# A change to a kernel

A Trainium2 kernel in raw Bass. Each change is traced through the code before it is run; then its result is given, and at the end why.

## The inputs

From the reference program:

~~~python
kernel_name = 'mk_vit_tower_d1_tok_img256_94b556'
~~~

The reference program's inputs, by name, type and shape:

~~~text
x: float32 [8, 3, 512, 512]
L0_tok_Wp: float32 [768, 256]
L0_tok_bp: float32 [256]
L0_tok_W1: float32 [2, 256]
L0_tok_b1: float32 [256]
L0_tok_W2: float32 [256, 256]
L0_tok_b2: float32 [256]
L0_attn_ln_gamma: float32 [256]
L0_attn_ln_beta: float32 [256]
L0_attn_W_qkv: float32 [768, 256]
L0_attn_W_gate: float32 [256, 256]
L0_attn_b_gate: float32 [256]
L0_attn_W_final: float32 [256, 256]
L0_attn_b_final: float32 [256]
L0_ffn_W1: float32 [256, 1024]
L0_ffn_b1: float32 [1024]
L0_ffn_Wg: float32 [1024, 8]
L0_ffn_bg: float32 [8]
L0_ffn_Wd: float32 [8, 1024, 256]
L0_ffn_bd: float32 [8, 256]
~~~

## The kernel

This version passes the check below. Parts that the changes do not touch are left out, as marked.

~~~python
from contextlib import ExitStack
import concourse.bass as bass
from concourse import mybir
F32 = mybir.dt.float32
F32R = mybir.dt.float32r
I32 = mybir.dt.int32
ALU = mybir.AluOpType
ACT = mybir.ActivationFunctionType
AX_X = mybir.AxisListType.X
P = 128
IMAGES = 8
TOKENS = 1024
TILES = TOKENS // P
ALL_TILES = IMAGES * TILES
D = 256
DC = D // P
KC = 3 * 16 * 16 // P
HALF = TOKENS // 2
HEADS, HD = 8, 32
GROUPS = HEADS // 4
STEPS = HEADS * TILES
HID = 1024
HC = HID // P
EXPERTS = 8
SLOTS = ALL_TILES + EXPERTS
GROUP = 2
SORT_GROUPS = SLOTS // GROUP
WD_BUFFERS = 4
WD_PIECES = 2 * EXPERTS
G_STEPS = STEPS // GROUPS
PR = 8
SR = 2
O_BANK, SPARE = 4, 6
EPS = 1e-5
SCALE = float(HD) ** -0.5
def vit_layer_kernel(nc, x, w_patch, pos_in, pos_w1, pos_w2, pos_bias, ln_gamma, ln_beta, w_qk, w_v,
                     w_gate, b_gate, w_final, b_final, w_ffn1, b_ffn1, w_router, b_router, w_down,
                     b_down, identity, pick_in, upper, rank, slot_start, column, token_id, out):
    xn_rows = nc.dram_tensor("xn_rows", (ALL_TILES * P, D), F32).ap()
    h_rows = nc.dram_tensor("h_rows", (ALL_TILES * P, D), F32).ap()
    h_view = h_rows.rearrange("(b t p) d -> b p t d", b=IMAGES, t=TILES)
    xn_view = xn_rows.rearrange("(b t p) d -> b p t d", b=IMAGES, t=TILES)
    out_rows = out.rearrange("b t d -> (b t) d")
    with ExitStack() as ctx:
        def sem(name):
            return ctx.enter_context(nc.semaphore(name))
        def tensor(stack, name, shape, dt=F32):
            return stack.enter_context(nc.sbuf_tensor(name, shape, dt))
        ps = ctx.enter_context(nc.psum_tensor("ps", [P, 8, 512], F32))
        ident = tensor(ctx, "ident", [P, P])
        wf1 = tensor(ctx, "wf1", [P, 2, DC, HID], F32R)
        bf1 = tensor(ctx, "bf1", [P, HC])
        ones = tensor(ctx, "ones", [P, P])
        logits = tensor(ctx, "logits", [P, ALL_TILES, EXPERTS])
        up = tensor(ctx, "up", [P, P])
        rnk = tensor(ctx, "rnk", [P, EXPERTS])
        brt = tensor(ctx, "brt", [P, EXPERTS])
        sst = tensor(ctx, "sst", [P, SLOTS])
        tid = tensor(ctx, "tid", [P, ALL_TILES])
        col = tensor(ctx, "col", [P, P])
        sa = ExitStack()
        wp = tensor(sa, "wp", [P, KC, D])
        wqk = tensor(sa, "wqk", [P, DC, 2 * D])
        wv = tensor(sa, "wv", [P, DC, D])
        wg = tensor(sa, "wg", [P, DC, D])
# ... lines 66 to 99 left out
        lt = tensor(rear, "lt", [P, 4, HALF])[:, 0, :]
        ht = tensor(rear, "ht", [P, HC, HALF])
        rear.close()
        posin = pr[0:3, 0, :]
        posw1 = pr[0:3, 1, 0:D]
        sa.close()
        sc = ExitStack()
        slot_prob = tensor(sc, "slot_prob", [P, SLOTS])
        slot_from = tensor(sc, "slot_from", [P, SLOTS], I32)
        slot_to = tensor(sc, "slot_to", [P, SLOTS], I32)
        slot_expert = tensor(sc, "slot_expert", [P, SLOTS], I32)
        wd = tensor(sc, "wd", [P, 2, EXPERTS, HC, D], F32R)
        bd = tensor(sc, "bd", [1, EXPERTS, D])
        sb = ExitStack()
        prob = tensor(sb, "prob", [P, ALL_TILES])
        place_i = tensor(sb, "place_i", [P, ALL_TILES], I32)
        low_f = tensor(sb, "low_f", [P, ALL_TILES])
        high_f = tensor(sb, "high_f", [P, ALL_TILES])
        row_hot = tensor(sb, "row_hot", [P, 2, 8, P])
        slot_val = tensor(sb, "slot_val", [P, 2, 8, 2, SLOTS])
        ee = tensor(sb, "ee", [P, ALL_TILES, EXPERTS])
        oh = tensor(sb, "oh", [P, ALL_TILES, EXPERTS])
        tot = tensor(sb, "tot", [P, ALL_TILES, EXPERTS])
        run = tensor(sb, "run", [P, ALL_TILES, EXPERTS])
        red = tensor(sb, "red", [P, 4, ALL_TILES])
        onesf = tensor(sb, "onesf", [P, ALL_TILES])
        cnt_i = tensor(sb, "cnt_i", [P, 2, EXPERTS], I32)
        cnt = tensor(sb, "cnt", [P, 3, EXPERTS])
        slot_f = tensor(sb, "slot_f", [P, 2, SLOTS])
        place_f = tensor(sb, "place_f", [P, ALL_TILES])
        low_i = tensor(sb, "low_i", [P, ALL_TILES], I32)
        wd_raw = tensor(sb, "wd_raw", [P, WD_BUFFERS, HC // 2, D])
        sb.close()
        idx = tensor(sc, "idx", [P, 2, GROUP], I32)
        xg = tensor(sc, "xg", [P, 2, GROUP, D])
        xgt = tensor(sc, "xgt", [P, 2, 2, DC, GROUP * P], F32R)
        hraw = tensor(sc, "hraw", [P, 2, GROUP * P])
        hg = tensor(sc, "hg", [P, 2, 2, HC, GROUP * P], F32R)
        back = tensor(sc, "back", [P, 2, GROUP], I32)
        pcol = tensor(sc, "pcol", [P, 2, GROUP])
        hr = tensor(sc, "hr", [P, 2, GROUP, D])
        sc.close()
        S = {}
        for name in ("consts setup pos_in pos_mm pos_relu pos_mm2 pos_done x_in0 x_in1 emb_mm emb_h "
                     "stats1 stats2 stats3 var1 var2 var3 eps1 eps2 eps3 rstd1 rstd2 rstd3 pow_ready "
                     "a_ready n_ready xn_ready tr_mm tr_read h_sum ha_ready qk_mm qk_hi qk_lo v_mm v_read "
                     "g_mm g_exp g_one g_ready stack0 stack1 score_mm max_done exp_done rinv_done vs_ready "
                     "pv_mm og_ready fin_mm fin_h h_out xn_out xt_mm xt_high xt_read ff_mm ff_act lg_mm lt_ready "
                     "lg2_mm lg_done bd_in wd_in0 wd_in1 wd_in2 wd_in3 wd_high wd_low chain r_exp r_oh r_mm slots_ready hot_ready val_ready sort_mm "
                     "idx_ready xg_in0 xg_in1 gt_mm gt_high gt_read wf1_high gf_mm gf_act hid_high hid_low "
                     "y_mm y_ready y_out0 y_out1 slots_in back_idx hr_in0 hr_in1 pcol_ready").split():
            S[name] = sem(name)
        def both(name):
            return S[name + "0"], S[name + "1"]
        x_in, stacked = both("x_in"), both("stack")
        xg_in, y_out, hr_in = (both(k) for k in ("xg_in", "y_out", "hr_in"))
        wd_in = [S[f"wd_in{i}"] for i in range(WD_BUFFERS)]
        FULL = 16 * GROUP
        def wd_piece(part, m):
            return wd[:, part].rearrange("p e k d -> p (e k) d")[:, bass.ds(m * (HC // 2), HC // 2), :]
        posr = nt
        posw2 = at[:, 0, 0:DC * D].rearrange("p (c d) -> p c d", c=DC)
        posbias = at[0:2, 1, 0:D]
        wf1_in = a[:].rearrange("p (c t) d -> p c (t d)", c=DC)
        N_CONSTS = 20
        def wait(eng, name, value):
            if not isinstance(value, int) or value > 0:
                eng.wait_ge(S[name] if isinstance(name, str) else name, value)
        def hold(eng, name, value):
            if not isinstance(value, int):
                value = eng.to_reg(value)
                eng.wait_ge(S["setup"], 1)
            wait(eng, name, value)
        def over_images(eng, body):
            body(0, 0, False, True)
            with eng.Fori(0, (IMAGES - 2) // 2) as j:
                body(j * 2 + 1, 1, True, True)
                body(j * 2 + 2, 0, True, True)
            body(IMAGES - 1, (IMAGES - 1) % 2, True, False)
        def over_groups(eng, body):
            body(0, 0)
            body(1, 1)
            with eng.Fori(1, SORT_GROUPS // 2) as j:
                body(j * 2, 0)
                body(j * 2 + 1, 1)
        def over_pairs(eng, count, body):
            body(0)
            with eng.Fori(1, count) as j:
                body(j)
        QK1_AT = {m: divmod(m, 2) for m in range(8)}
        EMBED_AT = {8 + m: divmod(m, 3) for m in range(24)}
        TURN_AT = {G_STEPS + 3 + j: j for j in range(8)}
# ... lines 192 to 194 left out
        NORM_AT = {2 + t: t for t in range(TILES)}
        INVERT_AT = {11 + 2 * q: q for q in range(8)}
        SCALE_AT = {4 * i + 4: i for i in range(15) if i != 7}
        WEIGH_AT = {k: [(i, j) for i in range(15) if i != 7 for j in range(4)
# ... lines 199 to 202 left out
        def _(sp):
            for dst, src in ((posin, pos_in), (posw1, pos_w1), (posw2, pos_w2), (posbias, pos_bias)):
                sp.dma_start(dst, src).then_inc(S["pos_in"], 16)
            for dst, src in ((wp[:], w_patch), (ident[:], identity), (vecs[:, 0, :], ln_gamma),
                             (vecs[:, 1, :], ln_beta), (vecs[:, 2, :], b_gate), (wqk[:], w_qk), (wv[:], w_v),
# ... lines 208 to 210 left out
                             (col[:], column)):
                sp.dma_start(dst, src).then_inc(S["consts"], 16)
            def load_tile(b, t):
                sp.dma_start(xt[:, t % 2], x[b, t]).then_inc(x_in[t % 2], 16)
            def load_rest(b):
                for t in range(2, TILES):
                    hold(sp, "emb_mm", b * TILES + t - 1)
                    load_tile(b, t)
            def load_stack(b, g):
                hold(sp, "qk_lo", b * 8 + 4 * (g + 1))
                hold(sp, "score_mm", b * STEPS + g * G_STEPS)
                for hh in range(4):
                    for r in range(3):
                        src = slice(32 * hh, 32 * hh + 32)
                        dst = slice(32 * r, 32 * r + 32)
                        sp.dma_start(stq[dst, hh, :].bitcast(F32), qk[src, 0, r % 2, :].bitcast(F32)
                                     ).then_inc(stacked[g], 16)
                        sp.dma_start(stk[dst, hh, :].bitcast(F32), qk[src, 1, r // 2, :].bitcast(F32)
                                     ).then_inc(stacked[g], 16)
# ... lines 230 to 232 left out
            def image(b, par, before, after):
                load_stack(b, 0)
                if after:
                    for t in range(2):
                        hold(sp, "emb_mm", b * TILES + 7 + t)
                        load_tile(b + 1, t)
                    load_rest(b + 1)
                load_stack(b, 1)
            over_images(sp, image)
            sp.wait_ge(S["lg_done"], 2 * IMAGES)
            sp.wait_ge(S["h_out"], 16 * IMAGES)
            sp.wait_ge(S["xn_out"], 16 * IMAGES)
            sp.dma_start(bd[:], b_down).then_inc(S["bd_in"], 16)
            def load_down(j):
                for i in range(WD_BUFFERS):
                    hold(sp, "wd_low", j * WD_BUFFERS + i + 1 - WD_BUFFERS)
                    sp.dma_start(wd_raw[:, i], w_down[j * WD_BUFFERS + i]).then_inc(wd_in[i], 16)
            over_pairs(sp, WD_PIECES // WD_BUFFERS, load_down)
            for i in range(2):
                sp.wait_ge(y_out[i], 16 * GROUP * (SORT_GROUPS // 2))
        @block.gpsimd
        def _(pool):
            nc.gpsimd.memset(half_neg[:], -0.5).then_inc(S["pow_ready"], 1)
            pool.wait_ge(S["pow_ready"], 1)
            def root(ln, b):
                hold(pool, f"var{ln}", b + 1)
                nc.gpsimd.tensor_scalar(vare[:, ln - 1], mv[:, ln - 1, :, 1], EPS, None, ALU.add
                                        ).then_inc(S[f"eps{ln}"], 1)
                wait(pool, f"eps{ln}", b + 1)
                nc.gpsimd.tensor_tensor(rstd[:, ln - 1], vare[:, ln - 1], half_neg[:], ALU.pow
                                        ).then_inc(S[f"rstd{ln}"], 1)
            def front(b, par):
                root(1, b)
                root(2, b)
                h = hres[:, par]
                hold(pool, "n_ready", b + 1)
                nc.gpsimd.tensor_tensor(h, h, a[:], ALU.add).then_inc(S["h_sum"], 1)
                wait(pool, "h_sum", b + 1)
                nc.gpsimd.tensor_tensor(h, h, bfin[:, None, :].broadcast_to([P, TILES, D]), ALU.add
                                        ).then_inc(S["ha_ready"], 1)
            def add_one(b):
                for j in range(4):
                    piece = gate[:, j // 2, (j % 2) * HALF:(j % 2 + 1) * HALF]
                    hold(pool, "g_exp", b * 4 + j + 1)
                    nc.gpsimd.tensor_scalar(piece, piece, 1.0, None, ALU.add).then_inc(S["g_one"], 1)
            def store_rear(b, par):
                hold(pool, "fin_h", b * 4 + 4)
                nc.gpsimd.dma_start(h_view[b], hres[:, par]).then_inc(S["h_out"], 16)
                hold(pool, "xn_ready", b + 1)
                nc.gpsimd.dma_start(xn_view[b], n[:]).then_inc(S["xn_out"], 16)
            front(0, 0)
            def image(b, par, before, after):
                if before:
                    root(3, b - 1)
                add_one(b)
                if before:
                    store_rear(b - 1, 1 - par)
                if after:
                    front(b + 1, 1 - par)
            over_images(pool, image)
            root(3, IMAGES - 1)
            store_rear(IMAGES - 1, (IMAGES - 1) % 2)
            def split_down(j):
                for i in range(WD_BUFFERS):
                    m = j * WD_BUFFERS + i
                    hold(pool, "wd_high", m + 1)
                    nc.gpsimd.tensor_tensor(wd_piece(1, m), wd_raw[:, i], wd_piece(0, m).bitcast(F32), ALU.subtract
                                            ).then_inc(S["wd_low"], 1)
            over_pairs(pool, WD_PIECES // WD_BUFFERS, split_down)
            pool.wait_ge(S["slots_in"], 1)
            pool.wait_ge(S["h_out"], 16 * IMAGES)
            pool.wait_ge(S["xn_out"], 16 * IMAGES)
            def gather_rows(g, i):
                hold(pool, "gt_mm", g * 2 - 2)
                hold(pool, hr_in[i], (g - i) * (FULL // 2))
                nc.gpsimd.tensor_copy(idx[:, i], slot_from[:, bass.ds(g * GROUP, GROUP)]).then_inc(S["idx_ready"], 1)
                hold(pool, "idx_ready", g + 1)
                for t in range(GROUP):
                    nc.gpsimd.indirect_dma_start(
                        xg[:, i, t, :], None, xn_rows,
                        bass.IndirectOffsetOnAxis(idx[:, i, t:t + 1], 0)).then_inc(xg_in[i], 16)
            def scatter_rows(g, i):
                hold(pool, "y_ready", g * 2 + 2)
                hold(pool, y_out[i], (g - i) * (FULL // 2))
                nc.gpsimd.tensor_copy(back[:, i], slot_to[:, bass.ds(g * GROUP, GROUP)]).then_inc(S["back_idx"], 1)
                hold(pool, "back_idx", g + 1)
                for t in range(GROUP):
                    nc.gpsimd.indirect_dma_start(
                        out_rows, bass.IndirectOffsetOnAxis(back[:, i, t:t + 1], 0), hr[:, i, t, :], None,
                        bounds_check=ALL_TILES * P - 1, oob_is_err=False).then_inc(y_out[i], 16)
            def gather_stream(g, i):
                hold(pool, y_out[i], (g - i) * (FULL // 2))
                for t in range(GROUP):
                    nc.gpsimd.indirect_dma_start(
                        hr[:, i, t, :], None, h_rows,
                        bass.IndirectOffsetOnAxis(idx[:, i, t:t + 1], 0)).then_inc(hr_in[i], 16)
            def turn(g, i):
                gather_rows(g + 1, 1 - i)
                scatter_rows(g - 2, i)
                gather_stream(g, i)
# ... lines 333 to 348 left out
        def _(pe):
            mm = nc.tensor.matmul
            def spare(j):
                return ps[:, SPARE + j % 2, :]
            pe.wait_ge(S["pos_in"], 16 * 4)
            for c in range(DC):
                for hf in range(2):
                    mm(ps[:, 2 * c + hf, :], posw1[:, c * P:(c + 1) * P], posin[:, hf * HALF:(hf + 1) * HALF],
                       start=True, stop=True).then_inc(S["pos_mm"], 1)
            pe.wait_ge(S["pos_relu"], 4)
            pe.wait_ge(S["setup"], 1)
            for t in range(TILES):
                o = ps[:, 4 + t // 2, (t % 2) * D:(t % 2 + 1) * D]
                for c in range(DC):
                    mm(o, posr[:, c, t * P:(t + 1) * P], posw2[:, c, :], start=(c == 0), stop=False, skip_group_check=True)
                mm(o, ones[0:2, :], posbias, start=False, stop=True, skip_group_check=True).then_inc(S["pos_mm2"], 1)
            pe.wait_ge(S["pos_done"], 4)
            def embed(b, t, part):
                if part == 0:
                    wait(pe, x_in[t % 2], b * 64 + 16 * (t // 2 + 1))
                    if t >= 2:
                        wait(pe, "emb_h", b * TILES + t - 1)
                for k in range(2 * part, 2 * part + 2):
                    last = mm(spare(t)[:, 0:D], xt[:, t % 2, k, :], wp[:, k, :], start=(k == 0), stop=(k == KC - 1))
                if part == 2:
                    last.then_inc(S["emb_mm"], 1)
            def turn(b, j):
                hf, w = j // 4, j % 4
                wait(pe, "n_ready", b + 1)
                if j >= 2:
                    wait(pe, "tr_read", b * 8 + j - 1)
                src, c = (n, a)[w // 2], w % 2
                for t in range(4):
                    last = nc.tensor.transpose(spare(j)[:, t * P:(t + 1) * P],
                                               src[:, 4 * hf + t, c * P:(c + 1) * P], ident[:])
                last.then_inc(S["tr_mm"], 1)
            def project(b, g, j, c):
                hf, w = j // 2, j % 2
                if j >= 2 and c == 0:
                    wait(pe, "qk_lo", b * 8 + 4 * g + j - 1)
                last = mm(spare(j), wqk[:, c, w * D + g * P:w * D + (g + 1) * P],
                          nt[:, c, hf * HALF:(hf + 1) * HALF], start=(c == 0), stop=(c == DC - 1))
                if c == DC - 1:
                    last.then_inc(S["qk_mm"], 1)
            def score(b, k):
                g, i, hh = k // G_STEPS, (k % G_STEPS) // 4, k % 4
                if k % G_STEPS == 0:
                    wait(pe, stacked[g], (b * 24 + 24) * 16)
                if k >= SR:
                    wait(pe, "exp_done", b * STEPS + k - SR + 1)
                for j in range(2):
                    last = mm(ps[:, 2 * (k % SR) + j, :], stq[:, hh, i * P:(i + 1) * P],
                              stk[:, hh, j * 512:(j + 1) * 512], start=True, stop=True)
                last.then_inc(S["score_mm"], 1)
# ... lines 403 to 425 left out
            def gates(b, c2, hf):
                for c in range(DC):
                    last = mm(spare(hf), wg[:, c, c2 * P:(c2 + 1) * P],
                              at[:, c, hf * HALF:(hf + 1) * HALF], start=(c == 0), stop=(c == DC - 1))
                last.then_inc(S["g_mm"], 1)
# ... lines 431 to 442 left out
            def norm_turn(b, exps):
                wait(pe, "xn_ready", b + 1)
                for j in range(4):
                    hf, c = j // 2, j % 2
                    if j % 2 == 0:
                        wait(pe, "exp_done", exps - 1 + j // 2)
                    for t in range(4):
                        last = nc.tensor.transpose(ps[:, j, t * P:(t + 1) * P],
                                                   n[:, 4 * hf + t, c * P:(c + 1) * P], ident[:])
                    last.then_inc(S["xt_mm"], 1)
            def hidden(b, hf, k, bank):
                half = slice(hf * HALF, (hf + 1) * HALF)
                for c in range(DC):
                    w_high, w_low = wf1[:, 0, c, k * P:(k + 1) * P], wf1[:, 1, c, k * P:(k + 1) * P]
                    mm(spare(bank), w_high, nt_high[:, c, half], start=(c == 0), stop=False)
                    mm(spare(bank), w_high, nt_low[:, c, half], start=False, stop=False)
                    last = mm(spare(bank), w_low, nt_high[:, c, half], start=False, stop=(c == DC - 1))
                last.then_inc(S["ff_mm"], 1)
            def partial_logits(b, hf, bank):
                wait(pe, "ff_act", b * 16 + 8 * hf + 8)
                for k in range(HC):
                    cg = 32 * (k % 4)
                    last = mm(spare(bank)[cg:cg + 32, :], wr[:, k, :], ht[:, k, :], start=(k < 4), stop=(k >= 4))
                last.then_inc(S["lg_mm"], 1)
            def turn_logits(b, hf, bank):
                wait(pe, "lt_ready", b * 2 + hf + 1)
                for t in range(4):
                    last = mm(spare(bank)[:, t * EXPERTS:(t + 1) * EXPERTS], lt[:, t * P:(t + 1) * P], pick[:],
                              start=True, stop=True)
                last.then_inc(S["lg2_mm"], 1)
            def router(b):
                for k in range(HC):
                    if k == 0:
                        wait(pe, "xt_read", b * 4 + 4)
                    if k >= 2:
                        wait(pe, "ff_act", b * 16 + k - 1)
                    hidden(b, 0, k, k)
                partial_logits(b, 0, 0)
                hidden(b, 1, 0, 1)
                turn_logits(b, 0, 0)
                for k in range(1, HC):
                    if k == 2:
                        wait(pe, "lg_done", b * 2 + 1)
                    else:
                        wait(pe, "ff_act", b * 16 + 8 + (k - 1 if k > 2 else 1))
                    hidden(b, 1, k, 1 if k == 1 else k)
# ... lines 489 to 501 left out
            def image(b, par, before, after):
# ... lines 503 to 517 left out
                for k in range(STEPS):
# ... lines 519 to 544 left out
                    if after and k in TURN_AT:
                        if before and TURN_AT[k] == 0:
                            wait(pe, "lg_done", b * 2)
                        turn(b + 1, TURN_AT[k])
                    if after and k in QK0_AT:
# ... lines 550 to 555 left out
            over_images(pe, image)
            for j in range(4):
                weigh(IMAGES - 1, 15, j)
            final(IMAGES - 1)
            pe.wait_ge(S["fin_h"], IMAGES * 4)
            norm_turn(IMAGES - 1, IMAGES * STEPS)
            router(IMAGES - 1)
            partial_logits(IMAGES - 1, 1, 0)
            turn_logits(IMAGES - 1, 1, 1)
            pe.wait_ge(S["r_oh"], 1)
            oh_flat = oh[:].rearrange("p t e -> p (t e)")
            mm(ps[:, 0, :], up[:], oh_flat, start=True, stop=True)
            mm(ps[:, 1, :], ones[:], oh_flat, start=True, stop=True).then_inc(S["r_mm"], 1)
            def sort(j, first, last):
                for i in range(2):
                    wait(pe, "val_ready", j * 2 + i + 1)
                    for t in range(8):
                        done = mm(ps[:, 2, 0:2 * SLOTS], row_hot[:, i, t, :], slot_val[:, i, t],
                                  start=(first and i == 0 and t == 0), stop=(last and i == 1 and t == 7),
                                  skip_group_check=True)
                    done.then_inc(S["sort_mm"], 1)
            SORT_PAIRS = ALL_TILES // 16
            sort(0, True, False)
            with pe.Fori(1, SORT_PAIRS - 1) as j:
                sort(j, False, False)
            sort(SORT_PAIRS - 1, False, True)
            pe.wait_ge(S["slots_ready"], 1)
            def turn_group(g, i):
                wait(pe, xg_in[i], (g - i) * (FULL // 2) + FULL)
                for c in range(DC):
                    wait(pe, "gt_read", g * 2 + c - 1)
                    for t in range(GROUP):
                        last = nc.tensor.transpose(ps[:, c, t * P:(t + 1) * P],
                                                   xg[:, i, t, c * P:(c + 1) * P], ident[:])
                    last.then_inc(S["gt_mm"], 1)
            def group_hidden(g, i):
                wait(pe, "gt_read", g * 2 + 2)
                for k in range(HC):
                    wait(pe, "gf_act", g * 8 + k - 3)
                    for c in range(DC):
                        for part, (w_part, x_part) in enumerate(((0, 0), (0, 1), (1, 0))):
                            last = mm(ps[:, 2 + k % 4, 0:GROUP * P], wf1[:, w_part, c, k * P:(k + 1) * P],
                                      xgt[:, i, x_part, c, :], start=(c == 0 and part == 0),
                                      stop=(c == DC - 1 and part == 2))
                    last.then_inc(S["gf_mm"], 1)
            def group_rows(g, i):
                wait(pe, "hid_low", g * 8 + 8)
                for t in range(GROUP):
                    wait(pe, "y_ready", g * 2 + t - 1)
                    e = pe.value_load(slot_expert[0:1, bass.ds(g * GROUP + t, 1)], min_val=0, max_val=EXPERTS - 1)
                    o = ps[:, 6 + t, 0:D]
                    for k in range(HC):
                        for h_part, w_part in ((0, 0), (0, 1), (1, 0)):
                            mm(o, hg[:, i, h_part, k, t * P:(t + 1) * P], wd[:, w_part, bass.ds(e, 1), k, :],
                               start=(k == 0 and h_part == w_part), stop=False)
                    mm(o, ones[0:1, :], bd[0:1, bass.ds(e, 1), :], start=False, stop=True).then_inc(S["y_mm"], 1)
            def stage(g, i):
                group_hidden(g, i)
                turn_group(g + 1, 1 - i)
                group_rows(g - 1, 1 - i)
            turn_group(0, 0)
            group_hidden(0, 0)
            turn_group(1, 1)
            pe.wait_ge(S["wd_low"], WD_PIECES)
            pe.wait_ge(S["bd_in"], 16)
            stage(1, 1)
            with pe.Fori(1, SORT_GROUPS // 2 - 1) as j:
                stage(j * 2, 0)
                stage(j * 2 + 1, 1)
            stage(SORT_GROUPS - 2, 0)
            group_hidden(SORT_GROUPS - 1, 1)
            group_rows(SORT_GROUPS - 2, 0)
            group_rows(SORT_GROUPS - 1, 1)
        @block.scalar
        def _(act):
            actv = nc.scalar.activation
            def spare(j):
                return ps[:, SPARE + j % 2, :]
            for j in range(4):
                act.wait_ge(S["pos_mm"], j + 1)
                actv(posr[:, j // 2, (j % 2) * HALF:(j % 2 + 1) * HALF], ps[:, j, :], ACT.Relu).then_inc(S["pos_relu"], 1)
            for j in range(4):
                act.wait_ge(S["pos_mm2"], 2 * j + 2)
                actv(posb[:, 2 * j:2 * j + 2, :].rearrange("p t d -> p (t d)"), ps[:, 4 + j, :], ACT.Identity
                     ).then_inc(S["pos_done"], 1)
            act.wait_ge(S["consts"], 16 * N_CONSTS)
            actv(wf1[:, 0], wf1_in, ACT.Identity).then_inc(S["wf1_high"], 1)
            def turned(b, j):
                hf, w = j // 4, j % 4
                wait(act, "tr_mm", b * 8 + j + 1)
                if w < 2:
                    actv(nt[:, w, hf * HALF:(hf + 1) * HALF], spare(j), ACT.Identity,
                         bias=beta[:, w:w + 1], scale=gamma[:, w:w + 1]).then_inc(S["tr_read"], 1)
                else:
                    actv(at[:, w - 2, hf * HALF:(hf + 1) * HALF], spare(j), ACT.Identity).then_inc(S["tr_read"], 1)
            def high(b, g, j):
                hf, w = j // 2, j % 2
                wait(act, "qk_mm", b * 8 + 4 * g + j + 1)
                if j == 0:
                    if g == 0:
                        wait(act, stacked[1], b * 24 * 16)
                    else:
                        wait(act, stacked[0], (b * 24 + 24) * 16)
                actv(qk[:, w, 0, hf * HALF:(hf + 1) * HALF], spare(j), ACT.Identity,
                     scale=(SCALE if w == 0 else 1.0)).then_inc(S["qk_hi"], 1)
            def gated_exp(b, c, hf):
                wait(act, "g_mm", b * 4 + 2 * c + hf + 1)
                actv(gate[:, c, hf * HALF:(hf + 1) * HALF], spare(hf), ACT.Exp,
                     bias=nbgate[:, c:c + 1], scale=-1.0).then_inc(S["g_exp"], 1)
            def router(b):
                for j in range(4):
                    wait(act, "xt_mm", b * 4 + j + 1)
                    actv(nt_high[:, j % 2, (j // 2) * HALF:(j // 2 + 1) * HALF], ps[:, j, :], ACT.Identity).then_inc(S["xt_high"], 1)
                for hf in range(2):
                    for k in range(HC):
                        bank = 1 if hf == 1 and k == 0 else k
                        wait(act, "ff_mm", b * 16 + 8 * hf + k + 1)
                        if hf == 1:
                            wait(act, "lg_mm", b * 2 + 1)
                        actv(ht[:, k, :], spare(bank), ACT.Gelu, bias=bf1[:, k:k + 1]).then_inc(S["ff_act"], 1)
            for j in range(8):
                turned(0, j)
            for j in range(4):
                high(0, 0, j)
            def image(b, par, before, after):
                for j in range(4):
                    wait(act, "v_mm", b * 4 + j + 1)
                    wait(act, "vs_ready", b * 16)
                    actv(v[:, 2 * j:2 * j + 2, :].rearrange("p t d -> p (t d)"), spare(j), ACT.Identity
                         ).then_inc(S["v_read"], 1)
                if before:
                    wait(act, "fin_mm", b * 4)
                for j in range(4):
                    gated_exp(b, j // 2, j % 2)
                for k in range(STEPS):
                    if k == G_STEPS and before:
                        router(b - 1)
                    wait(act, "max_done", b * STEPS + k + 1)
                    if before and k == G_STEPS + 2:
                        wait(act, "lg2_mm", b * 2)
                    if before and k == G_STEPS + 4:
                        wait(act, "lg_mm", b * 2)
                    if k >= PR:
                        wait(act, "pv_mm", b * 16 + (k - PR) // 4 + 1)
                    actv(pr[:, k % PR, :], ps[:, 2 * (k % SR):2 * (k % SR) + 2, :].rearrange("p a n -> p (a n)"),
                         ACT.Exp, bias=nmax[:, k % 16:k % 16 + 1], accum_out=rsum[:, k % 16:k % 16 + 1]
                         ).then_inc(S["exp_done"], 1)
                    if after and k in TURN_AT:
                        turned(b + 1, TURN_AT[k])
                    if k in QK1_AT and QK1_AT[k][1] == 1:
                        high(b, 1, QK1_AT[k][0])
                    if after and k in QK0_AT and QK0_AT[k][1] == 1:
                        high(b + 1, 0, QK0_AT[k][0])
            over_images(act, image)
            router(IMAGES - 1)
            act.wait_ge(S["r_exp"], 1)
            actv(ee[:], ee[:], ACT.Exp).then_inc(S["r_exp"], 1)
            def high_down(j):
                for i in range(WD_BUFFERS):
                    wait(act, wd_in[i], j * 16 + 16)
                    actv(wd_piece(0, j * WD_BUFFERS + i), wd_raw[:, i], ACT.Identity).then_inc(S["wd_high"], 1)
            over_pairs(act, WD_PIECES // WD_BUFFERS, high_down)
            def group_hidden(g, i):
                for c in range(DC):
                    wait(act, "gt_mm", g * 2 + c + 1)
                    actv(xgt[:, i, 0, c, :], ps[:, c, 0:GROUP * P], ACT.Identity).then_inc(S["gt_high"], 1)
                for k in range(HC):
                    wait(act, "gf_mm", g * 8 + k + 1)
                    wait(act, "hid_low", g * 8 + k - 1)
                    actv(hraw[:, k % 2, :], ps[:, 2 + k % 4, 0:GROUP * P], ACT.Gelu, bias=bf1[:, k:k + 1]
                         ).then_inc(S["gf_act"], 1)
            over_groups(act, group_hidden)
        @block.vector
        def _(dve):
            V = nc.vector
            def spare(j):
                return ps[:, SPARE + j % 2, :]
            V.memset(ones[:], 1.0).then_inc(S["setup"], 1)
            dve.wait_ge(S["consts"], 16 * N_CONSTS)
            V.tensor_scalar(nbgate[:], bgate, -1.0, None, ALU.mult).then_inc(S["setup"], 1)
            dve.wait_ge(S["setup"], 2)
            dve.wait_ge(S["wf1_high"], 1)
            V.tensor_tensor(wf1[:, 1], wf1_in, wf1[:, 0].bitcast(F32), ALU.subtract
                            ).then_inc(S["setup"], 1)
            def stats(src, b, ln):
                for t in range(TILES):
                    last = V.bn_stats(bst[:, ln - 1, t, :], src[:, t, :])
                last.then_inc(S[f"stats{ln}"], 1)
                hold(dve, f"stats{ln}", b + 1)
                for t in range(TILES):
                    last = V.bn_aggr(mv[:, ln - 1, t, :], bst[:, ln - 1, t, :])
                last.then_inc(S[f"var{ln}"], 1)
            def normalise(dst, src, b, ln, done):
                hold(dve, f"rstd{ln}", b + 1)
                for t in range(TILES):
                    last = V.tensor_scalar(dst[:, t, :], src[:, t, :], mv[:, ln - 1, t, 0:1],
                                           rstd[:, ln - 1, t:t + 1], ALU.subtract, ALU.mult)
                last.then_inc(S[done], 1)
            def embedded(b, par, t):
                wait(dve, "emb_mm", b * TILES + t + 1)
                if t == 0:
                    wait(dve, "h_out", b * 16 - 16)
                V.tensor_tensor(hres[:, par, t, :], spare(t)[:, 0:D], posb[:, t, :], ALU.add).then_inc(S["emb_h"], 1)
            def norm_1(b, par):
                wait(dve, "emb_h", b * TILES + TILES)
                stats(hres[:, par], b, 1)
                normalise(a, hres[:, par], b, 1, "a_ready")
            def stats_2(b):
                wait(dve, "a_ready", b + 1)
                stats(a, b, 2)
            def norm_2(b, before):
                if before:
                    wait(dve, "xn_out", b * 16 - 16)
                    wait(dve, "xt_mm", b * 4 - 4)
                normalise(n, a, b, 2, "n_ready")
            def low(b, g, j):
                hf, w = j // 2, j % 2
                wait(dve, "qk_hi", b * 8 + 4 * g + j + 1)
                V.scalar_tensor_tensor(
                    qk[:, w, 1, hf * HALF:(hf + 1) * HALF], spare(j), SCALE if w == 0 else 1.0,
                    qk[:, w, 0, hf * HALF:(hf + 1) * HALF].bitcast(F32), ALU.mult, ALU.subtract
                ).then_inc(S["qk_lo"], 1)
            def scale_v(b, gi):
                g, i = gi // TILES, gi % TILES
                col = (4 * gi) % 16
                wait(dve, "exp_done", b * STEPS + 4 * gi + 4)
                V.reciprocal(rinv[:, gi % 2, :], rsum[:, col:col + 4]).then_inc(S["rinv_done"], 1)
                wait(dve, "rinv_done", b * 16 + gi + 1)
                wait(dve, "pv_mm", b * 16 + gi - 1)
                V.tensor_tensor(vs[:, gi % 2], v[:, i, g * P:(g + 1) * P].rearrange("p (a d) -> p a d", a=4),
                                rinv[:, gi % 2, :, None].broadcast_to([P, 4, HD]), ALU.mult).then_inc(S["vs_ready"], 1)
            def invert(b, c, q):
                if q % 4 == 0:
                    wait(dve, "g_one", b * 4 + 2 * c + q // 4 + 1)
                piece = gate[:, c, q * P:(q + 1) * P]
                V.reciprocal(piece, piece).then_inc(S["g_ready"], 1)
            def gated(b, g):
                wait(dve, "pv_mm", b * 16 + 8 * (g + 1))
                wait(dve, "g_ready", b * 16 + 8 * (g + 1))
                for j in range(2):
                    piece = gate[:, g, j * 512:(j + 1) * 512]
                    V.tensor_tensor(piece, ps[:, O_BANK + j, :], piece, ALU.mult).then_inc(S["og_ready"], 1)
            def added(b, par):
                h = hres[:, par].rearrange("p t d -> p (t d)")
                wait(dve, "ha_ready", b + 1)
                for j in range(4):
                    wait(dve, "fin_mm", b * 4 + j + 1)
                    V.tensor_tensor(h[:, j * 512:(j + 1) * 512], h[:, j * 512:(j + 1) * 512], spare(j), ALU.add
                                    ).then_inc(S["fin_h"], 1)
            def stats_3(b, par):
                wait(dve, "fin_h", b * 4 + 4)
                stats(hres[:, par], b, 3)
            def norm_3(b, par, t):
                if t == 0:
                    wait(dve, "tr_mm", b * 8 + 16 if not isinstance(b, int) or b < IMAGES - 1 else b * 8 + 8)
                    hold(dve, "rstd3", b + 1)
                last = V.tensor_scalar(n[:, t, :], hres[:, par, t, :], mv[:, 2, t, 0:1], rstd[:, 2, t:t + 1],
                                       ALU.subtract, ALU.mult)
                if t == TILES - 1:
                    last.then_inc(S["xn_ready"], 1)
            def low_norm(b):
                for j in range(4):
                    piece = slice((j // 2) * HALF, (j // 2 + 1) * HALF)
                    wait(dve, "xt_high", b * 4 + j + 1)
                    V.tensor_tensor(nt_low[:, j % 2, piece], ps[:, j, :], nt_high[:, j % 2, piece].bitcast(F32), ALU.subtract
                                    ).then_inc(S["xt_read"], 1)
            def logit_sums(b, hf):
                wait(dve, "lg_mm", b * 2 + hf + 1)
                if hf == 1:
                    wait(dve, "lg2_mm", b * 2 + 1)
                V.tensor_copy(lt, spare(0)).then_inc(S["lt_ready"], 1)
            def keep_logits(b, hf):
                wait(dve, "lg2_mm", b * 2 + hf + 1)
                V.tensor_copy(logits[:, bass.ds(b * TILES + 4 * hf, 4), :],
                              spare(hf)[:, 0:4 * EXPERTS].rearrange("p (t e) -> p t e", e=EXPERTS)
                              ).then_inc(S["lg_done"], 1)
            for t in range(TILES):
                embedded(0, 0, t)
# ... lines 834 to 838 left out
            def image(b, par, before, after):
# ... lines 840 to 844 left out
                for k in range(STEPS):
# ... lines 846 to 862 left out
                    V.reduce_max(nmax[:, k % 16:k % 16 + 1],
                                 ps[:, 2 * (k % SR):2 * (k % SR) + 2, :].rearrange("p a n -> p (a n)"),
                                 AX_X, negate=True).then_inc(S["max_done"], 1)
                    if before and k == G_STEPS:
                        logit_sums(b - 1, 1)
# ... lines 868 to 895 left out
            def link(ins):
                links[0] += 1
                ins.then_inc(S["chain"], 1)
                dve.wait_ge(S["chain"], links[0])
            wide = [P, ALL_TILES, EXPERTS]
            dve.wait_ge(S["lg_done"], 2 * IMAGES)
            dve.wait_ge(S["h_out"], 16 * IMAGES)
            dve.wait_ge(S["xn_out"], 16 * IMAGES)
            link(V.tensor_tensor(logits[:], logits[:], brt[:, None, :].broadcast_to(wide), ALU.add))
            link(V.reduce_max(red[:, 0, :], logits[:], AX_X))
            V.tensor_tensor(ee[:], logits[:], red[:, 0, :, None].broadcast_to(wide), ALU.subtract).then_inc(S["r_exp"], 1)
            link(V.memset(onesf[:], 1.0))
            dve.wait_ge(S["r_exp"], 2)
            link(V.reduce_max(red[:, 1, :], ee[:], AX_X))
            link(V.tensor_tensor(oh[:], ee[:], red[:, 1, :, None].broadcast_to(wide), ALU.is_ge))
            link(V.tensor_tensor(oh[:], oh[:], rnk[:, None, :].broadcast_to(wide), ALU.mult))
            link(V.reduce_max(red[:, 3, :], oh[:], AX_X))
            V.tensor_tensor(oh[:], oh[:], red[:, 3, :, None].broadcast_to(wide), ALU.is_equal).then_inc(S["r_oh"], 1)
            link(V.reduce_sum(red[:, 2, :], ee[:], AX_X))
            link(V.reciprocal(red[:, 2, :], red[:, 2, :]))
            link(V.tensor_tensor(prob[:], red[:, 1, :], red[:, 2, :], ALU.mult))
            dve.wait_ge(S["r_mm"], 1)
            link(V.tensor_copy(tot[:].rearrange("p t e -> p (t e)"), ps[:, 1, :]))
            for e in range(EXPERTS):
# ... lines 920 to 935 left out
            def select(j):
                for i in range(2):
                    tiles = bass.ds(j * 16 + 8 * i, 8)
                    def each(src, width):
                        return src[:, tiles, None].broadcast_to([P, 8, width])
                    wait(dve, "sort_mm", j * 2 + i - 1)
                    V.tensor_tensor(slot_val[:, i, :, 1, :], sst[:, None, :].broadcast_to([P, 8, SLOTS]),
                                    each(high_f, SLOTS), ALU.is_equal).then_inc(S["hot_ready"], 1)
                    V.tensor_tensor(row_hot[:, i], col[:, None, :].broadcast_to([P, 8, P]),
                                    each(low_f, P), ALU.is_equal)
                    wait(dve, "hot_ready", j * 2 + i + 1)
                    V.tensor_tensor(slot_val[:, i, :, 0, :], slot_val[:, i, :, 1, :], each(tid, SLOTS), ALU.mult)
                    V.tensor_tensor(slot_val[:, i, :, 1, :], slot_val[:, i, :, 1, :], each(prob, SLOTS), ALU.mult
                                    ).then_inc(S["val_ready"], 1)
            over_pairs(dve, ALL_TILES // 16, select)
            for e in range(EXPERTS):
                link(V.scalar_tensor_tensor(slot_f[:, (e + 1) % 2, :], sst[:], cnt[:, 1, e:e + 1], slot_f[:, e % 2, :],
                                            ALU.is_ge, ALU.add))
            V.tensor_scalar(slot_expert[:], slot_f[:, EXPERTS % 2, :], float(EXPERTS - 1), None, ALU.min).then_inc(S["slots_ready"], 1)
            dve.wait_ge(S["sort_mm"], ALL_TILES // 8)
            V.tensor_scalar(slot_to[:], ps[:, 2, 0:SLOTS], float(ALL_TILES * P), None, ALU.add)
            V.tensor_scalar(slot_from[:], ps[:, 2, 0:SLOTS], float(ALL_TILES * P), float(ALL_TILES * P - 1),
                            ALU.add, ALU.min)
            V.tensor_copy(slot_prob[:], ps[:, 2, SLOTS:2 * SLOTS]).then_inc(S["slots_in"], 1)
            def turned_rows(g, i):
                for c in range(DC):
                    wait(dve, "gt_high", g * 2 + c + 1)
                    V.tensor_tensor(xgt[:, i, 1, c, :], ps[:, c, 0:GROUP * P], xgt[:, i, 0, c, :].bitcast(F32), ALU.subtract
                                    ).then_inc(S["gt_read"], 1)
            def split_hidden(g, i):
                wait(dve, "y_mm", g * 2 - 2)
                for k in range(HC):
                    high_part, low_part = hg[:, i, 0, k, :], hg[:, i, 1, k, :]
                    wait(dve, "gf_act", g * 8 + k + 1)
                    V.tensor_copy(high_part, hraw[:, k % 2, :]).then_inc(S["hid_high"], 1)
                    wait(dve, "hid_high", g * 8 + k + 1)
                    V.tensor_tensor(low_part, hraw[:, k % 2, :], high_part.bitcast(F32), ALU.subtract
                                    ).then_inc(S["hid_low"], 1)
            def expert_rows(g, i):
                V.tensor_copy(pcol[:, i], slot_prob[:, bass.ds(g * GROUP, GROUP)]).then_inc(S["pcol_ready"], 1)
                wait(dve, "pcol_ready", g + 1)
                wait(dve, hr_in[i], (g - i) * (FULL // 2) + FULL)
                for t in range(GROUP):
                    wait(dve, "y_mm", g * 2 + t + 1)
                    V.scalar_tensor_tensor(hr[:, i, t, :], ps[:, 6 + t, 0:D], pcol[:, i, t:t + 1], hr[:, i, t, :],
                                           ALU.mult, ALU.add).then_inc(S["y_ready"], 1)
            def stage(g, i):
                split_hidden(g, i)
                turned_rows(g + 1, 1 - i)
                expert_rows(g - 1, 1 - i)
            turned_rows(0, 0)
            split_hidden(0, 0)
            turned_rows(1, 1)
            stage(1, 1)
            with dve.Fori(1, SORT_GROUPS // 2 - 1) as j:
                stage(j * 2, 0)
                stage(j * 2 + 1, 1)
            stage(SORT_GROUPS - 2, 0)
            split_hidden(SORT_GROUPS - 1, 1)
            expert_rows(SORT_GROUPS - 2, 0)
            expert_rows(SORT_GROUPS - 1, 1)
def kernel(**inputs):
    import numpy as np
    import concourse.bacc as bacc
    from concourse.bass_utils import run_bass_kernel_spmd
    c = np.ascontiguousarray
    def chunked(w):
        return c(w.reshape(-1, P, w.shape[-1]).transpose(1, 0, 2))
# ... lines 1004 to 1008 left out
    pos_in = np.stack([np.repeat(grid, 32), np.tile(grid, 32), np.ones(TOKENS, f32)])
    w_qkv = a["L0_attn_W_qkv"].T
    router = np.concatenate([a["L0_ffn_Wg"], np.zeros((HID, 32 - EXPERTS), f32)], 1)
    pick = np.tile(np.concatenate([np.eye(EXPERTS, dtype=f32), np.zeros((32 - EXPERTS, EXPERTS), f32)]), (4, 1))
    rank = np.tile((EXPERTS - np.arange(EXPERTS, dtype=f32)), (P, 1))
    tid = (np.arange(ALL_TILES)[None, :] * P + np.arange(P)[:, None] - ALL_TILES * P).astype(f32)
    arrays = {
        "x_in": x,
        "w_patch": chunked(a["L0_tok_Wp"]),
        "pos_in": c(pos_in),
        "pos_w1": c(np.concatenate([a["L0_tok_W1"], a["L0_tok_b1"][None]], 0)),
        "pos_w2": chunked(a["L0_tok_W2"]),
        "pos_bias": c(np.stack([a["L0_tok_b2"], a["L0_tok_bp"]])),
        "ln_gamma": c(a["L0_attn_ln_gamma"].reshape(DC, P).T),
        "ln_beta": c(a["L0_attn_ln_beta"].reshape(DC, P).T),
        "w_qk": chunked(w_qkv[:, :2 * D]),
        "w_v": chunked(w_qkv[:, 2 * D:]),
        "w_gate": chunked(a["L0_attn_W_gate"].T),
        "b_gate": c(a["L0_attn_b_gate"].reshape(DC, P).T),
        "w_final": chunked(a["L0_attn_W_final"].T),
        "b_final": c(np.tile(a["L0_attn_b_final"], (P, 1))),
        "w_ffn1": chunked(a["L0_ffn_W1"]),
        "b_ffn1": c(a["L0_ffn_b1"].reshape(HC, P).T),
        "w_router": chunked(router),
        "b_router": c(np.tile(a["L0_ffn_bg"], (P, 1))),
        "w_down": c(a["L0_ffn_Wd"].reshape(WD_PIECES, HC // 2, P, D).transpose(0, 2, 1, 3)),
        "b_down": c(a["L0_ffn_bd"][None]),
        "identity": np.eye(P, dtype=f32),
        "pick_in": pick,
        "upper": np.triu(np.ones((P, P), f32), 1),
        "rank": c(rank),
        "slot_start": c(np.tile(np.arange(SLOTS, dtype=f32) * P, (P, 1))),
        "column": c(np.tile(np.arange(P, dtype=f32), (P, 1))),
        "token_id": c(tid),
    }
    nc = bacc.Bacc("TRN2", target_bir_lowering=False, num_devices=1)
    aps = [nc.dram_tensor(k, v.shape, mybir.dt.from_np(v.dtype), kind="ExternalInput").ap() for k, v in arrays.items()]
    aps.append(nc.dram_tensor("out", (IMAGES, TOKENS, D), F32, kind="ExternalOutput").ap())
    vit_layer_kernel(nc, *aps)
# ... lines 1048 to 1050 left out
~~~

## The check

Each version is built for the chip and then run in the instruction-level simulator with its race detector on. The run must end, and the outputs must be finite and agree with the reference within bounds. A version can fail by a data race, a semaphore race, a deadlock, NaN or inf, wrong values, a read of memory that it has not written, or a refusal by the build. The simulator fills memory that was never written with NaN and refuses most reads of bytes that still belong to an earlier tile. The race detector takes semaphore waits and drains, with what follows from them, as order. Queue order serves between TensorE's matmuls and transposes, except in the row-tile case below; on another engine it does not order a compute instruction's write after an earlier compute instruction's read, whatever the distance. It also counts as data races, when nothing orders them, two engines on one PSUM bank and 32-partition quadrant, reads included; two matmuls from different row tiles of one tiling mode into one bank and quadrant; and two Pool instructions in which different Q7 cores both read or both write the same 16 partitions, the cores being counted from each operand's start partition. A wait on an engine's compute instruction covers its earlier compute instructions. Most reads of SBUF or PSUM bytes last written under another tensor's name are refused, padding included.

## Change 1, to the kernel above

~~~diff
--- before.py
+++ after.py
@@ -50,7 +50,7 @@
         ident = tensor(ctx, "ident", [P, P])
         wf1 = tensor(ctx, "wf1", [P, 2, DC, HID], F32R)
         bf1 = tensor(ctx, "bf1", [P, HC])
-        ones = tensor(ctx, "ones", [P, P])
+        ones = tensor(ctx, "ones", [P, P], F32R)
         logits = tensor(ctx, "logits", [P, ALL_TILES, EXPERTS])
         up = tensor(ctx, "up", [P, P])
         rnk = tensor(ctx, "rnk", [P, EXPERTS])
@@ -109,7 +109,7 @@
         slot_to = tensor(sc, "slot_to", [P, SLOTS], I32)
         slot_expert = tensor(sc, "slot_expert", [P, SLOTS], I32)
         wd = tensor(sc, "wd", [P, 2, EXPERTS, HC, D], F32R)
-        bd = tensor(sc, "bd", [1, EXPERTS, D])
+        bd = tensor(sc, "bd", [2, EXPERTS, D], F32R)
         sb = ExitStack()
         prob = tensor(sb, "prob", [P, ALL_TILES])
         place_i = tensor(sb, "place_i", [P, ALL_TILES], I32)
@@ -128,6 +128,8 @@
         slot_f = tensor(sb, "slot_f", [P, 2, SLOTS])
         place_f = tensor(sb, "place_f", [P, ALL_TILES])
         low_i = tensor(sb, "low_i", [P, ALL_TILES], I32)
+        bd_raw = tensor(sb, "bd_raw", [EXPERTS, D])
+        bd_parts = tensor(sb, "bd_parts", [EXPERTS, 2, D], F32R)
         wd_raw = tensor(sb, "wd_raw", [P, WD_BUFFERS, HC // 2, D])
         sb.close()
         idx = tensor(sc, "idx", [P, 2, GROUP], I32)
@@ -145,7 +147,7 @@
                      "a_ready n_ready xn_ready tr_mm tr_read h_sum ha_ready qk_mm qk_hi qk_lo v_mm v_read "
                      "g_mm g_exp g_one g_ready stack0 stack1 score_mm max_done exp_done rinv_done vs_ready "
                      "pv_mm og_ready fin_mm fin_h h_out xn_out xt_mm xt_high xt_read ff_mm ff_act lg_mm lt_ready "
-                     "lg2_mm lg_done bd_in wd_in0 wd_in1 wd_in2 wd_in3 wd_high wd_low chain r_exp r_oh r_mm slots_ready hot_ready val_ready sort_mm "
+                     "lg2_mm lg_done bd_raw_in bd_high bd_low bd_in wd_in0 wd_in1 wd_in2 wd_in3 wd_high wd_low chain r_exp r_oh r_mm slots_ready hot_ready val_ready sort_mm "
                      "idx_ready xg_in0 xg_in1 gt_mm gt_high gt_read wf1_high gf_mm gf_act hid_high hid_low "
                      "y_mm y_ready y_out0 y_out1 slots_in back_idx hr_in0 hr_in1 pcol_ready").split():
             S[name] = sem(name)
@@ -242,12 +244,17 @@
             sp.wait_ge(S["lg_done"], 2 * IMAGES)
             sp.wait_ge(S["h_out"], 16 * IMAGES)
             sp.wait_ge(S["xn_out"], 16 * IMAGES)
-            sp.dma_start(bd[:], b_down).then_inc(S["bd_in"], 16)
+            sp.dma_start(bd_raw[:], b_down).then_inc(S["bd_raw_in"], 16)
             def load_down(j):
                 for i in range(WD_BUFFERS):
                     hold(sp, "wd_low", j * WD_BUFFERS + i + 1 - WD_BUFFERS)
                     sp.dma_start(wd_raw[:, i], w_down[j * WD_BUFFERS + i]).then_inc(wd_in[i], 16)
             over_pairs(sp, WD_PIECES // WD_BUFFERS, load_down)
+            sp.wait_ge(S["bd_low"], 1)
+            for part in range(2):
+                for e in range(EXPERTS):
+                    sp.dma_start(bd[part:part + 1, e, :].bitcast(F32), bd_parts[e:e + 1, part, :].bitcast(F32)
+                                 ).then_inc(S["bd_in"], 16)
             for i in range(2):
                 sp.wait_ge(y_out[i], 16 * GROUP * (SORT_GROUPS // 2))
         @block.gpsimd
@@ -292,6 +299,9 @@
             over_images(pool, image)
             root(3, IMAGES - 1)
             store_rear(IMAGES - 1, (IMAGES - 1) % 2)
+            pool.wait_ge(S["bd_high"], 1)
+            nc.gpsimd.tensor_tensor(bd_parts[:, 1], bd_raw[:], bd_parts[:, 0].bitcast(F32), ALU.subtract
+                                    ).then_inc(S["bd_low"], 1)
             def split_down(j):
                 for i in range(WD_BUFFERS):
                     m = j * WD_BUFFERS + i
@@ -361,7 +371,7 @@
                 o = ps[:, 4 + t // 2, (t % 2) * D:(t % 2 + 1) * D]
                 for c in range(DC):
                     mm(o, posr[:, c, t * P:(t + 1) * P], posw2[:, c, :], start=(c == 0), stop=False, skip_group_check=True)
-                mm(o, ones[0:2, :], posbias, start=False, stop=True, skip_group_check=True).then_inc(S["pos_mm2"], 1)
+                mm(o, ones[0:2, :].bitcast(F32), posbias, start=False, stop=True, skip_group_check=True).then_inc(S["pos_mm2"], 1)
             pe.wait_ge(S["pos_done"], 4)
             def embed(b, t, part):
                 if part == 0:
@@ -565,7 +575,7 @@
             pe.wait_ge(S["r_oh"], 1)
             oh_flat = oh[:].rearrange("p t e -> p (t e)")
             mm(ps[:, 0, :], up[:], oh_flat, start=True, stop=True)
-            mm(ps[:, 1, :], ones[:], oh_flat, start=True, stop=True).then_inc(S["r_mm"], 1)
+            mm(ps[:, 1, :], ones[:].bitcast(F32), oh_flat, start=True, stop=True).then_inc(S["r_mm"], 1)
             def sort(j, first, last):
                 for i in range(2):
                     wait(pe, "val_ready", j * 2 + i + 1)
@@ -608,7 +618,7 @@
                         for h_part, w_part in ((0, 0), (0, 1), (1, 0)):
                             mm(o, hg[:, i, h_part, k, t * P:(t + 1) * P], wd[:, w_part, bass.ds(e, 1), k, :],
                                start=(k == 0 and h_part == w_part), stop=False)
-                    mm(o, ones[0:1, :], bd[0:1, bass.ds(e, 1), :], start=False, stop=True).then_inc(S["y_mm"], 1)
+                    mm(o, ones[0:2, :], bd[:, bass.ds(e, 1), :], start=False, stop=True).then_inc(S["y_mm"], 1)
             def stage(g, i):
                 group_hidden(g, i)
                 turn_group(g + 1, 1 - i)
@@ -617,7 +627,7 @@
             group_hidden(0, 0)
             turn_group(1, 1)
             pe.wait_ge(S["wd_low"], WD_PIECES)
-            pe.wait_ge(S["bd_in"], 16)
+            pe.wait_ge(S["bd_in"], 16 * 2 * EXPERTS)
             stage(1, 1)
             with pe.Fori(1, SORT_GROUPS // 2 - 1) as j:
                 stage(j * 2, 0)
@@ -710,6 +720,8 @@
             router(IMAGES - 1)
             act.wait_ge(S["r_exp"], 1)
             actv(ee[:], ee[:], ACT.Exp).then_inc(S["r_exp"], 1)
+            act.wait_ge(S["bd_raw_in"], 16)
+            actv(bd_parts[:, 0], bd_raw[:], ACT.Identity).then_inc(S["bd_high"], 1)
             def high_down(j):
                 for i in range(WD_BUFFERS):
                     wait(act, wd_in[i], j * 16 + 16)
@@ -730,7 +742,7 @@
             V = nc.vector
             def spare(j):
                 return ps[:, SPARE + j % 2, :]
-            V.memset(ones[:], 1.0).then_inc(S["setup"], 1)
+            V.memset(ones[:].bitcast(F32), 1.0).then_inc(S["setup"], 1)
             dve.wait_ge(S["consts"], 16 * N_CONSTS)
             V.tensor_scalar(nbgate[:], bgate, -1.0, None, ALU.mult).then_inc(S["setup"], 1)
             dve.wait_ge(S["setup"], 2)
@@ -1032,7 +1044,7 @@
         "w_router": chunked(router),
         "b_router": c(np.tile(a["L0_ffn_bg"], (P, 1))),
         "w_down": c(a["L0_ffn_Wd"].reshape(WD_PIECES, HC // 2, P, D).transpose(0, 2, 1, 3)),
-        "b_down": c(a["L0_ffn_bd"][None]),
+        "b_down": c(a["L0_ffn_bd"]),
         "identity": np.eye(P, dtype=f32),
         "pick_in": pick,
         "upper": np.triu(np.ones((P, P), f32), 1),
~~~

### Trace

1. Hunks in order.
 - `ones` becomes F32R, same 512 bytes.
 - `bd` goes from [1, 8, 256] to [2, 8, 256] F32R, still 8192 bytes per partition.
 - `bd_raw` (1024 bytes, partitions 0-7) and `bd_parts` (2048 bytes, partitions 0-7) are put in `sb` just before `wd_raw`.
 - Semaphores `bd_raw_in`, `bd_high`, `bd_low` are added.
 - SP loads `bd_raw`, later waits `bd_low` and issues 16 DMAs from `bd_parts` into `bd`.
 - Pool writes `bd_parts[:, 1]` before `split_down`.
 - PE: two bitcasts of `ones`, a K=2 bias matmul, and `bd_in` waited at 256.
 - ACT writes `bd_parts[:, 0]` after the `ee` exponent.
 - DVE memsets `ones` through an F32 view.
 - Host: `b_down` is (8, 256).

2. Space, in bytes per partition. The printed `ctx` tensors: 512+16384+32+512+2048+512+32+32+288+256+512 = 21120. `sc` before `sb`: 4*288+131072+8192 = 140416, so `sb` starts at 161536. Old `sb`: 1024 (four [P, 64] tensors)+8192+9216+8192+1024+256+64+96+576+256+256 = 29152, plus `wd_raw` 16384 = 45536. With 3072 more the peak is 210144. The Trainium skill gives about 208 KiB usable, 212992. The later set (`idx` 16, `xg` 4096, `xgt` 8192, `hraw` 2048, `hg` 32768, `back` 16, `pcol` 16, `hr` 4096 = 51248) sums to 212784, before rounding the 16-byte tensors up to 32, and already fit, which also leaves almost no room for unseen permanent tensors. The new peak is lower, so it fits.

3. New placements, relative to 161536. `bd_raw` 29152-30176, `bd_parts` 30176-32224, `wd_raw` 32224-48608. Later tensors, before rounding the 16-byte ones up to 32: `idx` 0-16, `xg` to 4112, `xgt` to 12304, `hraw` to 14352, `hg` 14352-47120, `back` to 47136, `pcol` to 47152, `hr` 47152-51248. Formerly `wd_raw` ended at 45536. It now reaches under `back`, `pcol` and the start of `hr`, and `hg` lies over both new tensors.

4. Can `hr`, `back` or `pcol` be written while `wd_raw` is in use? Pool's `split_down` waits `wd_high` up to 16, so the ACT reads and loads are finished. `gather_rows` waits `idx_ready`, a Pool completion that covers Pool's own subtractions. The `hr` gathers are issued after that. `back` is written by Pool later still. `pcol` is written by DVE in `expert_rows(0, 0)`, after `turned_rows(0, 0)` waited `gt_high`, which follows `gt_mm`, then `xg_in`, then that Pool wait. Ordered.

5. Who last reads `bd_raw`? ACT (`bd_high`) and Pool (`bd_low`). Both precede the same Pool chain, so later `hg` writes over `bd_raw` are ordered.

6. Who last reads `bd_parts`? Not an engine, but the 16 SP DMAs:
`sp.dma_start(bd[part:part + 1, e, :].bitcast(F32), bd_parts[e:e + 1, part, :].bitcast(F32)).then_inc(S["bd_in"], 16)`. Their only completion signal is `bd_in`, and the only waiter is PE, `pe.wait_ge(S["bd_in"], 16 * 2 * EXPERTS)`, placed after `group_hidden(0, 0)` and `turn_group(1, 1)`.

7. Which `hg` blocks cover 30176-32224? Each [256] row of `hg[:, i, part, k]` is 1024 bytes, with block number 16*i + 8*part + k. Block 15 is 29712-30736, block 16 is 30736-31760, block 17 is 31760-32784. So block 15, `hg[:, 0, 1, 7, :]`, overlaps `bd_parts[:, 0]` in 30176-30736. Blocks 16 and 17 are i=1, high part, k=0 and 1. `hg` uses all partitions, so partitions 0-7 are shared. Rounding the 16-byte tensors up to 32 moves block 15 by only 16 bytes and keeps the overlap.

8. What orders the block 15 write? `split_hidden(0, 0)` with k=7: `wait(dve, "y_mm", g * 2 - 2)` is -2 and emits nothing. Then `gf_act` >= 8 and `hid_high` >= 8. `gf_act` 8 comes from ACT after `gf_mm` 8, which PE's `group_hidden(0, 0)` posts before PE reaches the `bd_in` wait. Behind PE are `gt_read`, `xg_in`, and Pool's `wd_low` work. Does any of these imply the DMAs ended? Pool posts `bd_low` before `split_down`, and SP issues the DMAs only after `load_down` and `bd_low`. Pool, ACT and DVE never wait on anything SP does after them; the last `wd_in` increments belong to earlier DMAs. The Trainium skill says that only a DMA's full completion increment, not a part of it, shows it has landed, and that DMAs of one queue complete in no guaranteed order. Nothing orders the DMA read of `bd_parts[0:8, 0]` before the DVE write of `hg[:, 0, 1, 7, :]`.

9. Blocks 16 and 17, written by `split_hidden(1, 1)`: it needs `gf_act` 9, from PE `group_hidden(1, 1)` inside `stage(1, 1)`, which is after `bd_in` 256. Those writes are ordered. The fault is confined to i=0, first trip.

10. Remaining places. `bd_raw` is loaded after the same three waits that guarded the old `bd` load. ACT waits 16, Pool waits `bd_high`, SP waits `bd_low`; each count is single-producer and exact. Is there a cycle? Pool needs `bd_high`, ACT needs `r_exp` and `bd_raw_in`; SP's first four loads need no `wd_low`. No cycle. `bd_in` totals 16*16 = 256, so PE sees all pieces.

11. Values: `b_down` (8, 256) matches `bd_raw`. Row 0 of `bd` is the high part, row 1 the remainder, and ones over two partitions sum them. The stationary is [2, 128], the moving [2, 1, 256], both F32R, and both start at partition 0. `ones` is written by the memset as F32 bits; 1.0 needs no rounding, and `stq` is also filled through an F32 view. Pool's subtraction touches only SBUF. The router's `ones` matmul keeps F32 on both sides. These close.

12. Forecast. In simulated time the small DMAs probably finish long before group 0's hidden work, so values would be right, but the detector goes by waits. The one fault is the unordered pair of step 8: SP's DMA reads of `bd_parts` part 0 against DVE's write of `hg[:, 0, 1, 7, :]` on the reused bytes. It is present on every schedule, so a data race is expected.

Verdict before the run: it fails with a data race (chance of passing: 7 in 100).

### Result

The version failed with a data race.

~~~text
RaceCondition: Single-core race (core 0)
WRITE(hg) without proper synchronization with prior op READ(bd_parts) that updates bd_in to 16, but this WRITE only waited on bd_in >= 0. The prior op is SDMA packets on HWDGE queue of SP (qSPDynamicHW) engines 0,1,2,3,4,5,6,7,8,9,10,11,12,13,14,15 (#489 on engine 0).
Prior Instruction I-554 :  SP DMACopy wait:S[bd_low]>=1 out=[dt.float32@bd_set:[[2048, 1], [16, 16], [1, 16]]] in=[dt.float32@bd_parts_set:[[512, 1], [16, 16], [1, 16]]] queue=qSPDynamicHW mode=Copy oob_is_err=True cce_op=AluOpType.bypass single_packet=False ant_dge_precooked=False  update:S[bd_in]+=16
Current Instruction I-11190 : DVE TensorTensor wait:S[hid_high]>=8 out=[dt.float32r@hg_set+3840:[[8192, 128], [1, 256]]] in=[dt.float32@hraw_set+256:[[512, 128], [1, 256]], dt.float32@hg_set+1792:[[8192, 128], [1, 256]]] op=AluOpType.subtract  update:S[hid_low]++1
~~~

## Trying a fix

Step 8 found it. I-554 is the first of SP's 16 DMAs reading `bd_parts` part 0, taking `bd_in` to 16; I-11190 is DVE's k=7 low-part write, `hg_set+3840`, waiting only on `hid_high` >= 8. DVE must receive the full `bd_in` count first.

~~~diff
--- before.py
+++ after.py
@@ -997,4 +997,5 @@
                 expert_rows(g - 1, 1 - i)
             turned_rows(0, 0)
+            dve.wait_ge(S["bd_in"], 16 * 2 * EXPERTS)
             split_hidden(0, 0)
             turned_rows(1, 1)
~~~

All 16 DMAs together give `bd_in` 256, so DVE writes no `hg` block before their reads end. No cycle is visible: they need `bd_low` and SP's down loads, which need only earlier Pool and ACT work, none of it behind `split_hidden(0, 0)`. No space or semaphore is added, and PE keeps its own wait. The remaining risk is a second race or a wrong value that the first message hid, perhaps on the moved `wd_raw` bytes. Chance of passing: 90 in 100.

The patched version passed the check.

The run confirms that the added wait removes the race in the simulator; the patched version was not run on a chip. It cures the fault and keeps the whole change. It gives up DVE's overlap of blocks k=0 to 6, which do not touch `bd_parts`, with the copies. The forecast's "only earlier Pool and ACT work" is too narrow: `act.wait_ge(S["r_exp"], 1)` also needs earlier DVE work.

## Why change 1 failed

The deciding rule comes from the check's text and from the Trainium skill's DMA page: between SP's copy and DVE's write only semaphore waits or drains, with what follows from them, could give order, and a DMA's semaphore shows it finished only at the full completion increment. Before the change `b_down` went straight into `bd`, whose bytes are not reused, and these `sb` bytes were last read by ACT and Pool. On a chip the hazard is real: a late copy would carry hidden values into the bias.

The trace in hindsight. The forecast was right. Steps 6 to 8 decided it, and they hold. The sums of steps 2, 3 and 7 recount correctly for the printed tensors. Step 12's "probably finish long before group 0's hidden work" is a guess about timing that the result does not test. The pass of the patched version, which differs by one wait, settles the space, count, deadlock and value doubts of steps 2, 10 and 11 for the simulator.

To carry over. When a staging tensor in a closed stack gains a DMA as a reader, compute which later tensor reuses its bytes and check that each first writer there is ordered after that DMA's full completion count, by its own wait or through a chain of waits as in step 9, and not only after the engines that filled the staging tensor.
